# A change to a kernel

A Trainium2 kernel in Tile for eight cores. Each change is traced through the code before it is run; then its result is given, and at the end why.

## The inputs

From the reference program:

~~~python
kernel_name = 'mk_cond_resid_d4_seqx_r2_b9a6c9'
~~~

The reference program's inputs, by name, type and shape, before any split over the cores:

~~~text
x: bfloat16 [128, 128, 2048]
cond_128: bfloat16 [128, 128]
fside_S_0: bfloat16 [128]
L0_cond_weight: bfloat16 [128, 32, 9]
L0_cond_c_weight: bfloat16 [128, 128]
L1_cond_W0: bfloat16 [128, 128]
L1_cond_b0: bfloat16 [128]
L1_cond_W1: bfloat16 [128, 128]
L1_cond_b1: bfloat16 [128]
L1_cond_W2: bfloat16 [128, 8]
L1_cond_b2: bfloat16 [8]
L1_cond_weight: bfloat16 [8, 128, 128, 1]
L1_cond_bias_k: bfloat16 [8, 128]
L2_cond_W0: bfloat16 [128, 128]
L2_cond_b0: bfloat16 [128]
L2_cond_W1: bfloat16 [128, 128]
L2_cond_b1: bfloat16 [128]
L2_cond_W2: bfloat16 [128, 8]
L2_cond_b2: bfloat16 [8]
L2_cond_weight: bfloat16 [8, 128, 128, 1]
L2_cond_bias_k: bfloat16 [8, 128]
L3_cond_weight: bfloat16 [128, 32, 9]
L3_cond_c_weight: bfloat16 [128, 128]
~~~

## The kernel

This version passes the check below.

~~~python
from contextlib import ExitStack
from concourse import bass, mybir
from concourse.libnrt import ArmIdentity, get_dma_mask_from_physical
from concourse.masks import make_identity
NB = 18
NSLOT = 4
NRING = 9
NARMS = 128
L = 2048
H = L // 4
BF = mybir.dt.bfloat16
F32 = mybir.dt.float32
ACTF = mybir.ActivationFunctionType
ALU = mybir.AluOpType
AX = mybir.AxisListType
ET = mybir.EngineType
def input_shard_spec():
    return {}
def _routes():
    arms = [ArmIdentity(k, n=NARMS) for k in range(NARMS)]
    return {a.logical: a for a in arms}
def kernel(tc, ins, outs):
    nc = tc.nc
    out = outs[0]
    x = ins["x"]
    with ExitStack() as es:
        pool = es.enter_context(tc.tile_pool(name="keep", bufs=1))
        pbig = es.enter_context(tc.tile_pool(name="pbig", bufs=6, space=bass.MemoryType.PSUM))
        psml = es.enter_context(tc.tile_pool(name="psml", bufs=2, space=bass.MemoryType.PSUM))
        def ps_small(shape, dt, name):
            return psml.tile(shape, dt, name=name, tag="psml")
        def pbig_tile(name, shape=(128, H), dt=F32):
            return pbig.tile(list(shape), dt, name=name, tag="pbig")
        def sb(name, shape, dt=BF, tag=None):
            return pool.tile(shape, dt, name=name, tag=tag or name)
        def pair(name, shape, dt=BF):
            return [sb(f"{name}{i}", shape, dt) for i in range(2)]
        rbuf = sb("rbuf", [128, NSLOT, 7, L])
        o_ring = [sb(f"o{i}", [128, L]) for i in range(NRING)]
        xn = pair("xn", [128, L])
        X_t = pair("X", [128, 4, 514])
        P_t = pair("P", [128, 4, 514])
        y_t = pair("y", [128, 4, H])
        acc_t = pair("acc", [128, 128], F32)
        acc_odd = sb("acc_odd", [128, 128], F32)
        m0_t = pair("m0", [128, 128])
        m1_t = pair("m1", [128, 128])
        MT_t = pair("MT", [128, 128])
        bm_t = pair("bm", [128, 4], F32)
        ident = sb("ident", [128, 128])
        cond = sb("cond", [128, 128])
        W0 = pair("W0", [128, 128])
        W1 = pair("W1", [128, 128])
        W2 = sb("W2", [128, 2, 8])
        brow = sb("brow", [1, 5, 128])
        b2row = sb("b2row", [1, 2, 8])
        bk = sb("bk", [8, 2, 128])
        wn = pair("wn", [128, 32, 9])
        wp = pair("wp", [128, 16, 32])
        cw = pair("cw", [128, 128])
        wk = pair("wk", [128, 8, 128])
        w2T = sb("w2T", [128, 8, 128])
        Wt = pair("Wt", [128, 12, 128])
        onesb = sb("onesb", [1, 128])
        warm = sb("warm", [1, 8], F32)
        S = sb("S", [128, 4, 32])
        G = sb("G", [128, 4], F32)
        condT = sb("condT", [128, NB])
        bias = sb("bias", [128, 2, NB], F32)
        ex = sb("ex", [128, 2, NB, 8], F32)
        att = sb("att", [128, 2, NB, 8], F32)
        rs = sb("rs", [128, 2, NB], F32)
        bkT = sb("bkT", [128, 2, 8], F32)
        bv = sb("bv", [128, 2, NB], F32)
        b1v = sb("b1v", [128, NB])
        b2rep = sb("b2rep", [128, 4, NB], F32)
        dg = o_ring[NRING - 1][:].rearrange("p (i k c) -> p i k c", i=2, k=8)
        zeros = o_ring[0]
        ident_sq = ident[:, 0:128]
        def load_x(r, p):
            b = p * 2 + r if r < 2 else p * 16 + (r - 2)
            nc.sync.dma_start(out=xn[r % 2][:], in_=x[bass.ds(b, 1), :, :].rearrange("o c l -> (o c) l"))
        def load_wk(i):
            nc.sync.dma_start(
                out=wk[i][:],
                in_=ins[f"L{i + 1}_cond_weight"][:, :, :, :].rearrange("k o i u -> o k (i u)"),
            )
        phys = _routes()
        es.enter_context(tc.manual_schedule())
        nc.vector.memset(zeros[:, 0:128], 0.0)
        nc.scalar.dma_start(out=cond[:], in_=ins["cond_128"][:, :])
        nc.scalar.activation(warm[:], zeros[0:1, 0:8], ACTF.Gelu)
        nc.sync.dma_start(out=wn[0][:], in_=ins["L0_cond_weight"][:, :, :])
        pid_sp = nc.sync.partition_id()
        for i in (0, 1):
            nc.scalar.dma_start(out=W0[i][:], in_=ins[f"L{i + 1}_cond_W0"][:, :])
        for i in (0, 1):
            nc.sync.dma_start(out=W1[i][:], in_=ins[f"L{i + 1}_cond_W1"][:, :])
        for i in (0, 1):
            nc.sync.dma_start(out=W2[:, i, :], in_=ins[f"L{i + 1}_cond_W2"][:, :])
        load_x(0, pid_sp)
        for i, ln in ((0, "L0"), (1, "L3")):
            nc.sync.dma_start(out=cw[i][:], in_=ins[f"{ln}_cond_c_weight"][:, :])
        load_wk(0)
        load_wk(1)
        load_x(1, pid_sp)
        for i in (0, 1):
            nc.gpsimd.dma_start(out=brow[:, i, :], in_=ins[f"L{i + 1}_cond_b0"][:].unsqueeze(0))
        make_identity(nc, ident_sq)
        for i in (0, 1):
            nc.gpsimd.dma_start(out=brow[:, 2 + i, :], in_=ins[f"L{i + 1}_cond_b1"][:].unsqueeze(0))
        for i in (0, 1):
            nc.gpsimd.dma_start(out=b2row[:, i, :], in_=ins[f"L{i + 1}_cond_b2"][:].unsqueeze(0))
        nc.gpsimd.dma_start(out=brow[:, 4, :], in_=ins["fside_S_0"][:].unsqueeze(0))
        for i in (0, 1):
            nc.gpsimd.dma_start(out=bk[:, i, :], in_=ins[f"L{i + 1}_cond_bias_k"][:, :])
        nc.gpsimd.dma_start(out=wn[1][:], in_=ins["L3_cond_weight"][:, :, :])
        pid_v = nc.vector.partition_id()
        nc.vector.memset(onesb[:], 1.0)
        for w in wp:
            nc.vector.memset(w[:, 0:3, :], 0.0)
            nc.vector.memset(w[:, 12:16, :], 0.0)
        for P in X_t + P_t:
            nc.vector.memset(P[:, :, 0:1], 0.0)
            nc.vector.memset(P[:, :, 513:514], 0.0)
        nc.vector.memset(G[:], 0.0)
        for g in range(4):
            nc.vector.memset(G[32 * g : 32 * g + 32, g : g + 1], 1.0)
        def warm_pe(n):
            pz = ps_small([128, 128], F32, "pz")
            for _ in range(n):
                nc.tensor.matmul(pz[:], lhsT=zeros[:, 0:128], rhs=zeros[:, 0:128], start=True, stop=True)
        def evac(eng, o, i, b=None):
            if eng == "A":
                if b is None:
                    nc.scalar.copy(o, i)
                else:
                    nc.scalar.activation(o, i, ACTF.Identity, bias=b)
            elif b is None:
                nc.vector.tensor_copy(o, i)
            else:
                nc.vector.tensor_scalar(o, i, b, None, op0=ALU.add)
        def wp_fill(i, eng):
            eng.tensor_copy(wp[i][:, 3:12, :], wn[i][:].rearrange("p c t -> p t c"))
            eng.tensor_tensor(wp[i][:, 7, :], wp[i][:, 7, :], S[:, 0, :], op=ALU.add)
        def conv_weights(i, engs):
            for a in range(0, 12, 4):
                pw = pbig_tile("pw", (128, 4, 128), BF)
                for b in range(4):
                    nc.tensor.transpose(
                        pw[:, b, :],
                        wp[i][:, a + b : a + b + 4, :].rearrange("p t c -> p (t c)"),
                        ident_sq,
                    )
                evac(engs[a // 4], Wt[i][:, a : a + 4, :], pw[:])
        cwT = sb("cwT", [128, 2, 128], tag="wn0")
        def conv_bias_in():
            pc = ps_small([128, 2, 128], BF, "pc")
            for i in (0, 1):
                nc.tensor.transpose(pc[:, i, :], cw[i][:], ident_sq)
            nc.vector.tensor_copy(cwT[:], pc[:])
        def conv_bias():
            pb = ps_small([128, 2, NB], F32, "pb")
            for i in (0, 1):
                nc.tensor.matmul(pb[:, i, :], lhsT=cwT[:, i, :], rhs=condT[:], start=True, stop=False)
                nc.tensor.matmul(
                    pb[:, i, :], lhsT=brow[:, 4, :], rhs=onesb[:, 0:NB], start=False, stop=True
                )
            nc.vector.tensor_copy(bias[:], pb[:])
        def mlp(W, rhs, rows, h):
            ph = ps_small([128, 2, NB], F32, "ph")
            for i in (0, 1):
                nc.tensor.matmul(ph[:, i, :], lhsT=W[i][:], rhs=rhs(i), start=True, stop=False)
                nc.tensor.matmul(
                    ph[:, i, :], lhsT=brow[:, rows + i, :], rhs=onesb[:, 0:NB], start=False, stop=True
                )
            nc.scalar.activation(h[:], ph[:], ACTF.Gelu)
        def logits():
            lg = ps_small([128, 2, NB + 1, 8], F32, "lg")
            for i in (0, 1):
                for r in range(NB):
                    nc.tensor.matmul(
                        lg[:, i, r, :],
                        lhsT=h2[:, i, r : r + 1].broadcast_to([128, 128]),
                        rhs=W2[:, i, :],
                        start=True,
                        stop=True,
                    )
            return lg
        def logits_bias(lg):
            for i in (0, 1):
                nc.tensor.matmul(lg[:, i, NB, :], lhsT=onesb[:], rhs=b2row[:, i, :], start=True, stop=True)
        def shifted_logits(lg):
            mx = sb("mx", [128, 2, NB], F32)
            d = sb("d", [128, 2, NB, 8], F32)
            bb = sb("bb", [128, 2, 8], F32)
            nc.vector.tensor_copy(bb[:], lg[:, :, NB, :])
            nc.vector.tensor_tensor(
                d[:], lg[:, :, 0:NB, :], bb[:].unsqueeze(2).broadcast_to([128, 2, NB, 8]), op=ALU.add
            )
            nc.vector.tensor_reduce(mx[:], d[:], axis=AX.X, op=ALU.max)
            nc.vector.tensor_tensor(
                d[:], d[:], mx[:].unsqueeze(3).broadcast_to([128, 2, NB, 8]), op=ALU.subtract
            )
            return d
        def normalise():
            sm = sb("mx", [128, 2, NB], F32)
            nc.vector.tensor_reduce(sm[:], ex[:], axis=AX.X, op=ALU.add)
            nc.vector.reciprocal(rs[:], sm[:])
        def attention():
            nc.vector.tensor_tensor(
                att[:], ex[:], rs[:].unsqueeze(3).broadcast_to([128, 2, NB, 8]), op=ALU.mult
            )
        def mix_bias():
            pr = sb("pr", [128, 2, NB, 8], F32, tag="d")
            nc.vector.tensor_tensor(
                pr[:], att[:], bkT[:].unsqueeze(2).broadcast_to([128, 2, NB, 8]), op=ALU.mult
            )
            nc.vector.tensor_reduce(bv[:], pr[:], axis=AX.X, op=ALU.add)
            nc.vector.tensor_copy(b1v[:], bv[:, 0, :])
            gb = sb("gb", [128, 4, NB])
            nc.vector.tensor_tensor(
                gb[:],
                G[:].unsqueeze(2).broadcast_to([128, 4, NB]),
                bv[:, 1, :].unsqueeze(1).broadcast_to([128, 4, NB]),
                op=ALU.mult,
            )
            return gb
        def mix_bias_mm(gb):
            p4 = ps_small([128, 4, NB], F32, "p4")
            nc.tensor.matmul(p4[:], lhsT=S[:].rearrange("p a b -> p (a b)"), rhs=gb[:], start=True, stop=True)
            nc.vector.tensor_copy(b2rep[:], p4[:])
        def mats_mm(r):
            m0, m1, MT, bm = m0_t[r % 2], m1_t[r % 2], MT_t[r % 2], bm_t[r % 2]
            pm = ps_small([128, 132], F32, "pm")
            nc.tensor.matmul(pm[:, 0:128], lhsT=m0[:, 0:128], rhs=m1[:], start=True, stop=True)
            for g in range(4):
                for j in range(4):
                    nc.tensor.matmul(
                        pm[32 * j : 32 * j + 32, 128 + g : 129 + g],
                        lhsT=m1[:, 32 * g : 32 * g + 32],
                        rhs=b1v[:, r : r + 1],
                        start=True,
                        stop=True,
                    )
            nc.scalar.copy(MT[:], pm[:, 0:128])
            nc.vector.tensor_tensor(bm[:], pm[:, 128:132], b2rep[:, :, r], op=ALU.add)
        def stt_ops(r):
            ops = []
            for k in range(8):
                for i, w in ((0, wk[0]), (1, w2T)):
                    m = (m0_t, m1_t)[i][r % 2][:, 0:128]
                    acc = acc_t[i]
                    def op(i=i, k=k, w=w, m=m, acc=acc):
                        nc.vector.scalar_tensor_tensor(
                            m if k == 7 else acc[:],
                            w[:, k, :],
                            att[:, i, r, k : k + 1],
                            ident_sq if k == 0 else acc[:],
                            op0=ALU.mult,
                            op1=ALU.add,
                        )
                    ops.append(op)
            return ops
        queue = []
        def pop(n):
            for _ in range(min(n, len(queue))):
                queue.pop(0)()
        def poly_g(r, g, eng):
            ps = pbig_tile("psx")
            xv = xn[r % 2][:].rearrange("p (m j) -> p j m", j=4)
            for j in range(4):
                nc.tensor.matmul(
                    ps[32 * j : 32 * j + 32, :],
                    lhsT=ident[:, 32 * g : 32 * g + 32],
                    rhs=xv[:, j, :],
                    start=True,
                    stop=True,
                )
            evac(eng, X_t[r % 2][:, g, 1:513], ps[:])
        def conv_jp(i, r, jp, eng, lo=0, hi=H):
            src = (X_t, P_t)[i][r % 2]
            if i == 0:
                dst = y_t[r % 2][:, jp, lo:hi]
            else:
                dst = o_ring[r % NRING][:].rearrange("p (m j) -> p m j", j=4)[:, lo:hi, jp]
            ps = pbig_tile("psc")
            for s in range(3):
                for g in range(4):
                    nc.tensor.matmul(
                        ps[32 * g : 32 * g + 32, 0 : hi - lo],
                        lhsT=Wt[i][:, 4 * s - jp + 3, 32 * g : 32 * g + 32],
                        rhs=src[:, g, s + lo : s + hi],
                        start=s == 0,
                        stop=s == 2,
                    )
            evac(eng, dst, ps[:, 0 : hi - lo], bias[:, i, r : r + 1])
        def mix_g(r, g, eng, lo=0, hi=H):
            y, MT, bm = y_t[r % 2], MT_t[r % 2], bm_t[r % 2]
            ps = pbig_tile("psm")
            for j in range(4):
                nc.tensor.matmul(
                    ps[32 * j : 32 * j + 32, 0 : hi - lo],
                    lhsT=MT[:, 32 * g : 32 * g + 32],
                    rhs=y[:, j, lo:hi],
                    start=True,
                    stop=True,
                )
            evac(eng, P_t[r % 2][:, g, 1 + lo : 1 + hi], ps[:, 0 : hi - lo], bm[:, g : g + 1])
        def body(r, hi):
            for g in range(4):
                mix_g(r, g, "ADAA"[g])
                if g == 1:
                    pop(4)
            if r + 1 < hi:
                for jp in range(4):
                    conv_jp(0, r + 1, jp, "ADAA"[jp])
                    if jp == 1:
                        pop(4)
            if r + 2 < hi:
                for g in range(4):
                    poly_g(r + 2, g, "ADAA"[g])
                    if g == 1:
                        pop(4)
                if r + 4 < hi:
                    load_x(r + 4, pid)
            for jp in range(4):
                conv_jp(1, r, jp, "ADAA"[jp])
                if jp == 1:
                    pop(16)
                    if r + 1 < hi:
                        mats_mm(r + 1)
            if r + 2 < hi:
                queue.extend(stt_ops(r + 2))
        warm_pe(21)
        for g in range(4):
            q = slice(32 * g, 32 * g + 32)
            nc.vector.tensor_copy(S[q, :, :], ident[q, q].unsqueeze(1).broadcast_to([32, 4, 32]))
        wp_fill(0, nc.vector)
        pt = ps_small([128, 128], BF, "pt")
        nc.tensor.transpose(pt[:], cond[:], ident_sq)
        nc.vector.tensor_copy(condT[:, 0:2], pt[:, bass.ds(pid_v * 2, 2)])
        nc.vector.tensor_copy(condT[:, 2:NB], pt[:, bass.ds(pid_v * 16, 16)])
        warm_pe(3)
        h1 = sb("h1", [128, 2, NB])
        h2 = sb("h2", [128, 2, NB])
        conv_weights(0, "DDD")
        mlp(W0, lambda i: condT[:], 0, h1)
        warm_pe(8)
        mlp(W1, lambda i: h1[:, i, :], 2, h2)
        nc.scalar.activation(warm[:], onesb[:, 0:8], ACTF.Exp)
        lg = logits()
        warm_pe(4)
        poly_g(0, 0, "D")
        poly_g(0, 1, "A")
        logits_bias(lg)
        poly_g(0, 2, "A")
        poly_g(0, 3, "A")
        d0 = shifted_logits(lg)
        nc.scalar.activation(ex[:], d0[:], ACTF.Exp)
        conv_bias_in()
        halves = [(i, k) for i in (0, 1) for k in range(8)]
        def diag(sel, eng):
            for i, k in sel:
                e = ex[:, i, 0, k : k + 1]
                if eng == "A":
                    nc.scalar.activation(dg[:, i, k, :], ident_sq, ACTF.Copy, scale=e)
                else:
                    v = nc.vector if eng == "D" else nc.gpsimd
                    v.tensor_scalar(dg[:, i, k, :], ident_sq, e, None, op0=ALU.mult)
        diag(halves[13:16], "P")
        conv_bias()
        diag(halves[0:10], "D")
        diag(halves[10:13], "A")
        pid = nc.partition_id()
        wp_fill(1, nc.gpsimd)
        warm_pe(8)
        conv_jp(0, 0, 0, "A")
        normalise()
        tmp = o_ring[NRING - 2][:, 0:1024].rearrange("p (k c) -> p k c", k=8)
        nc.gpsimd.tensor_tensor(
            tmp, wk[0][:], ex[:, 0, 1, :].unsqueeze(2).broadcast_to([128, 8, 128]), op=ALU.mult
        )
        nc.gpsimd.tensor_tensor(tmp[:, 0:4], tmp[:, 0:4], tmp[:, 4:8], op=ALU.add)
        nc.gpsimd.tensor_tensor(tmp[:, 0:2], tmp[:, 0:2], tmp[:, 2:4], op=ALU.add)
        nc.gpsimd.tensor_tensor(acc_t[0][:], tmp[:, 0], tmp[:, 1], op=ALU.add)
        attention()
        pa = ps_small([128, 256], F32, "pa")
        for k in range(8):
            nc.tensor.matmul(pa[:, 0:128], lhsT=dg[:, 0, k, :], rhs=wk[0][:, k, :], start=k == 0, stop=k == 7)
        conv_jp(0, 0, 1, "A")
        for k in range(8):
            nc.tensor.matmul(pa[:, 128:256], lhsT=wk[1][:, k, :], rhs=dg[:, 1, k, :], start=k == 0, stop=k == 7)
        conv_jp(0, 0, 2, "A")
        for i, m in ((0, m0_t[0]), (1, m1_t[0])):
            nc.vector.scalar_tensor_tensor(
                m[:, 0:128],
                pa[:, 128 * i : 128 * i + 128],
                rs[:, i, 0:1],
                ident_sq,
                op0=ALU.mult,
                op1=ALU.add,
            )
        pk = ps_small([128, 2, 8], BF, "pk")
        for i in (0, 1):
            nc.tensor.transpose(pk[:, i, :], bk[:, i, :], ident[0:8, 0:8])
        nc.vector.tensor_copy(bkT[:], pk[:])
        gb0 = mix_bias()
        conv_jp(0, 0, 3, "A")
        mix_bias_mm(gb0)
        mats_mm(0)
        conv_weights(1, "DDD")
        mid, edge = H // 2, H // 2 + 16
        for g in range(4):
            mix_g(0, g, "ADAD"[g], 0, edge)
        for g in range(4):
            mix_g(0, g, "ADAD"[g], edge, H)
        for jp in range(4):
            conv_jp(1, 0, jp, "ADAD"[jp], 0, mid)
        for a in (0, 4):
            pw = pbig_tile("pw2", (128, 4, 128), BF)
            for b in range(4):
                nc.tensor.transpose(pw[:, b, :], wk[1][:, a + b, :], ident_sq)
            evac("AD"[a // 4], w2T[:, a : a + 4, :], pw[:])
        for jp in range(4):
            conv_jp(1, 0, jp, "ADAD"[jp], mid, H)
        load_x(2, pid)
        for g in range(4):
            poly_g(1, g, "ADAA"[g])
        nc.vector.scalar_tensor_tensor(
            m0_t[1][:, 0:128], acc_t[0][:], rs[:, 0, 1:2], ident_sq, op0=ALU.mult, op1=ALU.add
        )
        for k in range(8):
            acc = (acc_t[1], acc_odd)[k % 2]
            a1 = att[:, 1, 1, k : k + 1]
            if k == 1:
                nc.vector.tensor_scalar(acc[:], w2T[:, k, :], a1, None, op0=ALU.mult)
            else:
                nc.vector.scalar_tensor_tensor(
                    acc[:], w2T[:, k, :], a1, ident_sq if k == 0 else acc[:], op0=ALU.mult, op1=ALU.add
                )
        nc.vector.tensor_tensor(m1_t[1][:, 0:128], acc_t[1][:], acc_odd[:], op=ALU.add)
        queue.extend(stt_ops(2))
        for jp in range(4):
            conv_jp(0, 1, jp, "AAAA"[jp])
        mats_mm(1)
        for g in range(4):
            mix_g(1, g, "ADAD"[g])
        poly_g(2, 0, "A")
        for jp in range(4):
            conv_jp(1, 1, jp, "ADAD"[jp])
        for g in range(1, 4):
            poly_g(2, g, "A")
        pop(16)
        for jp in range(4):
            conv_jp(0, 2, jp, "AAAD"[jp])
        mats_mm(2)
        queue.extend(stt_ops(3))
        nsem = 7 * NSLOT + NSLOT + 1 + 7
        with tc.collective(replica_groups=[list(range(8))], shared_outs=[rbuf[:]], sems=nsem) as cc:
            recv = [cc.sems[7 * k : 7 * k + 7] for k in range(NSLOT)]
            credit = cc.sems[7 * NSLOT : 8 * NSLOT]
            done = cc.sems[8 * NSLOT]
            early = cc.sems[8 * NSLOT + 1 :]
            cols = [slice(0, L // 2), slice(L // 2, L)]
            def parts(r):
                if r == 0:
                    return [(cols[0], early), (cols[1], recv[0])]
                return [(slice(0, L), recv[r % NSLOT])]
            def exchange(lo, hi):
                for arm in tc.SwitchCoreId(engines=[ET.Pool, ET.SP], n=NARMS):
                    rank = arm.logical % 8
                    base = arm.logical - rank
                    root = phys[base]
                    if rank != 0:
                        mask = get_dma_mask_from_physical(int(arm), int(root))
                        for r in range(lo, hi):
                            s = r % NSLOT
                            if r >= NSLOT:
                                cc.wait_inc(credit[s], 1, block_collective=True)
                            for c, sems in parts(r):
                                cc.remote_dma(
                                    rbuf[:, s, rank - 1, c],
                                    o_ring[r % NRING][:, c],
                                    remote_sem=sems[rank - 1],
                                    pid=root.pa.pnc,
                                    routing_id=root.pa.rid,
                                    dma_engine_mask=mask,
                                )
                        continue
                    peers = [phys[base + p] for p in range(1, 8)]
                    incs = [bin(get_dma_mask_from_physical(int(q), int(arm))).count("1") for q in peers]
                    sent = 0
                    for r in range(lo, hi):
                        s = r % NSLOT
                        for c, sems in parts(r):
                            if r < 2:
                                nc.sync.dma_start(out=out[r, :, c], in_=o_ring[r][:, c])
                            for p in range(1, 8):
                                b = 2 * p + r if r < 2 else 16 * p + r - 2
                                cc.wait_inc(sems[p - 1], incs[p - 1], acquire=[rbuf[:, s, p - 1, c]])
                                nc.sync.dma_start(out=out[b, :, c], in_=rbuf[:, s, p - 1, c])
                        if r + NSLOT < NB:
                            for p, q in enumerate(peers):
                                m = get_dma_mask_from_physical(int(arm), int(q))
                                cc.remote_sem_update(
                                    credit[s],
                                    pid=q.pa.pnc,
                                    routing_id=q.pa.rid,
                                    dma_engine_mask=m & -m,
                                    release=[rbuf[:, s, p, :]],
                                    local_sem=done,
                                )
                                sent += 1
                    if sent:
                        cc.wait_inc(done, sent, block_collective=True)
            cut = NRING
            with tc.If(pid > 0):
                load_x(3, pid)
                load_x(4, pid)
                for g in range(4):
                    poly_g(3, g, "ADAD"[g])
                load_x(5, pid)
                for r in range(2, cut):
                    body(r, NB)
            exchange(0, cut)
            with tc.If(pid > 0):
                for r in range(cut, NB):
                    body(r, NB)
            exchange(cut, NB)
~~~

## The check

Each version is built for the chip and then run in the instruction-level simulator with its race detector on. The run must end, and the outputs must be finite and agree with the reference within bounds. A version can fail by a data race, a semaphore race, a deadlock, NaN or inf, wrong values, a read of memory that it has not written, or a refusal by the build. The simulator fills memory that was never written with NaN and refuses most reads of bytes that still belong to an earlier tile. Tile gives a tile its slot at its first write; tiles of one tag take their slots in the order in which the code first writes them, while other ready work may be reordered; a deadlock over slots is found when the kernel is built. The race detector takes semaphore waits and drains, with what follows from them, as order. Queue order serves between TensorE's matmuls and transposes, except in the row-tile case below; on another engine it does not order a compute instruction's write after an earlier compute instruction's read, whatever the distance. It also counts as data races, when nothing orders them, two engines on one PSUM bank and 32-partition quadrant, reads included; two matmuls from different row tiles of one tiling mode into one bank and quadrant; and two Pool instructions in which different Q7 cores both read or both write the same 16 partitions, the cores being counted from each operand's start partition. A wait on an engine's compute instruction covers its earlier compute instructions. Most reads of SBUF or PSUM bytes last written under another tensor's name are refused, padding included.

## Change 1, to the kernel above

~~~diff
--- before.py
+++ after.py
@@ -54,24 +54,25 @@
         W2 = sb("W2", [128, 2, 8])
         brow = sb("brow", [1, 5, 128])
         b2row = sb("b2row", [1, 2, 8])
-        bk = sb("bk", [8, 2, 128])
+        bk = sb("bk", [16, 2, 128])
         wn = pair("wn", [128, 32, 9])
         wp = pair("wp", [128, 16, 32])
         cw = pair("cw", [128, 128])
         wk = pair("wk", [128, 8, 128])
         w2T = sb("w2T", [128, 8, 128])
         Wt = pair("Wt", [128, 12, 128])
-        onesb = sb("onesb", [1, 128])
+        onesb = sb("onesb", [16, 128])
         warm = sb("warm", [1, 8], F32)
         S = sb("S", [128, 4, 32])
         G = sb("G", [128, 4], F32)
         condT = sb("condT", [128, NB])
         bias = sb("bias", [128, 2, NB], F32)
-        ex = sb("ex", [128, 2, NB, 8], F32)
+        ex = sb("ex", [128, 2, 2, 8], F32)
         att = sb("att", [128, 2, NB, 8], F32)
-        rs = sb("rs", [128, 2, NB], F32)
+        rs = sb("rs", [128, 2, 2], F32)
         bkT = sb("bkT", [128, 2, 8], F32)
-        bv = sb("bv", [128, 2, NB], F32)
+        NR = NB - 2
+        bv = sb("bv", [128, 2, 2], F32)
         b1v = sb("b1v", [128, NB])
         b2rep = sb("b2rep", [128, 4, NB], F32)
         dg = o_ring[NRING - 1][:].rearrange("p (i k c) -> p i k c", i=2, k=8)
@@ -113,10 +114,11 @@
             nc.gpsimd.dma_start(out=b2row[:, i, :], in_=ins[f"L{i + 1}_cond_b2"][:].unsqueeze(0))
         nc.gpsimd.dma_start(out=brow[:, 4, :], in_=ins["fside_S_0"][:].unsqueeze(0))
         for i in (0, 1):
-            nc.gpsimd.dma_start(out=bk[:, i, :], in_=ins[f"L{i + 1}_cond_bias_k"][:, :])
+            nc.gpsimd.dma_start(out=bk[8 * i : 8 * i + 8, i, :], in_=ins[f"L{i + 1}_cond_bias_k"][:, :])
         nc.gpsimd.dma_start(out=wn[1][:], in_=ins["L3_cond_weight"][:, :, :])
         pid_v = nc.vector.partition_id()
         nc.vector.memset(onesb[:], 1.0)
+        nc.vector.memset(bk[:], 0.0)
         for w in wp:
             nc.vector.memset(w[:, 0:3, :], 0.0)
             nc.vector.memset(w[:, 12:16, :], 0.0)
@@ -164,7 +166,7 @@
             for i in (0, 1):
                 nc.tensor.matmul(pb[:, i, :], lhsT=cwT[:, i, :], rhs=condT[:], start=True, stop=False)
                 nc.tensor.matmul(
-                    pb[:, i, :], lhsT=brow[:, 4, :], rhs=onesb[:, 0:NB], start=False, stop=True
+                    pb[:, i, :], lhsT=brow[:, 4, :], rhs=onesb[0:1, 0:NB], start=False, stop=True
                 )
             nc.vector.tensor_copy(bias[:], pb[:])
         def mlp(W, rhs, rows, h):
@@ -172,64 +174,99 @@
             for i in (0, 1):
                 nc.tensor.matmul(ph[:, i, :], lhsT=W[i][:], rhs=rhs(i), start=True, stop=False)
                 nc.tensor.matmul(
-                    ph[:, i, :], lhsT=brow[:, rows + i, :], rhs=onesb[:, 0:NB], start=False, stop=True
+                    ph[:, i, :], lhsT=brow[:, rows + i, :], rhs=onesb[0:1, 0:NB], start=False, stop=True
                 )
             nc.scalar.activation(h[:], ph[:], ACTF.Gelu)
-        def logits():
-            lg = ps_small([128, 2, NB + 1, 8], F32, "lg")
-            for i in (0, 1):
-                for r in range(NB):
-                    nc.tensor.matmul(
-                        lg[:, i, r, :],
-                        lhsT=h2[:, i, r : r + 1].broadcast_to([128, 128]),
-                        rhs=W2[:, i, :],
-                        start=True,
-                        stop=True,
-                    )
-            return lg
-        def logits_bias(lg):
-            for i in (0, 1):
-                nc.tensor.matmul(lg[:, i, NB, :], lhsT=onesb[:], rhs=b2row[:, i, :], start=True, stop=True)
-        def shifted_logits(lg):
-            mx = sb("mx", [128, 2, NB], F32)
-            d = sb("d", [128, 2, NB, 8], F32)
+        def softmax_first(lg):
+            v = lg[:, 0:48].rearrange("p (i r k) -> p i r k", i=2, r=3)
+            mx = sb("mx", [128, 2, 2], F32)
+            d = sb("d", [128, 2, 2, 8], F32)
             bb = sb("bb", [128, 2, 8], F32)
-            nc.vector.tensor_copy(bb[:], lg[:, :, NB, :])
+            nc.vector.tensor_copy(bb[:], v[:, :, 2, :])
             nc.vector.tensor_tensor(
-                d[:], lg[:, :, 0:NB, :], bb[:].unsqueeze(2).broadcast_to([128, 2, NB, 8]), op=ALU.add
+                d[:], v[:, :, 0:2, :], bb[:].unsqueeze(2).broadcast_to([128, 2, 2, 8]), op=ALU.add
             )
             nc.vector.tensor_reduce(mx[:], d[:], axis=AX.X, op=ALU.max)
             nc.vector.tensor_tensor(
-                d[:], d[:], mx[:].unsqueeze(3).broadcast_to([128, 2, NB, 8]), op=ALU.subtract
-            )
-            return d
-        def normalise():
-            sm = sb("mx", [128, 2, NB], F32)
-            nc.vector.tensor_reduce(sm[:], ex[:], axis=AX.X, op=ALU.add)
+                d[:], d[:], mx[:].unsqueeze(3).broadcast_to([128, 2, 2, 8]), op=ALU.subtract
+            )
+            nc.scalar.activation(ex[:, :, 0:2, :], d[:], ACTF.Exp)
+        def normalise_first():
+            sm = sb("sm", [128, 2, 2], F32, tag="mx")
+            nc.vector.tensor_reduce(sm[:], ex[:, :, 0:2, :], axis=AX.X, op=ALU.add)
             nc.vector.reciprocal(rs[:], sm[:])
-        def attention():
             nc.vector.tensor_tensor(
-                att[:], ex[:], rs[:].unsqueeze(3).broadcast_to([128, 2, NB, 8]), op=ALU.mult
-            )
-        def mix_bias():
-            pr = sb("pr", [128, 2, NB, 8], F32, tag="d")
+                att[:, :, 0:2, :],
+                ex[:, :, 0:2, :],
+                rs[:].unsqueeze(3).broadcast_to([128, 2, 2, 8]),
+                op=ALU.mult,
+            )
+        def mix_bias_first():
+            pr = sb("pr", [128, 2, 2, 8], F32, tag="d")
             nc.vector.tensor_tensor(
-                pr[:], att[:], bkT[:].unsqueeze(2).broadcast_to([128, 2, NB, 8]), op=ALU.mult
-            )
-            nc.vector.tensor_reduce(bv[:], pr[:], axis=AX.X, op=ALU.add)
-            nc.vector.tensor_copy(b1v[:], bv[:, 0, :])
-            gb = sb("gb", [128, 4, NB])
+                pr[:],
+                att[:, :, 0:2, :],
+                bkT[:].unsqueeze(2).broadcast_to([128, 2, 2, 8]),
+                op=ALU.mult,
+            )
+            nc.vector.tensor_reduce(bv[:, :, 0:2], pr[:], axis=AX.X, op=ALU.add)
+            return mix_bias_rows(bv[:], 0, 2)
+        def mix_bias_rows(src, r0, n):
+            nc.vector.tensor_copy(b1v[:, r0 : r0 + n], src[:, 0, :])
+            gb = sb(f"gb{r0}", [128, 4, n])
             nc.vector.tensor_tensor(
                 gb[:],
-                G[:].unsqueeze(2).broadcast_to([128, 4, NB]),
-                bv[:, 1, :].unsqueeze(1).broadcast_to([128, 4, NB]),
+                G[:].unsqueeze(2).broadcast_to([128, 4, n]),
+                src[:, 1, :].unsqueeze(1).broadcast_to([128, 4, n]),
                 op=ALU.mult,
             )
             return gb
-        def mix_bias_mm(gb):
-            p4 = ps_small([128, 4, NB], F32, "p4")
+        def mix_bias_mm(gb, r0, n):
+            p4 = ps_small([128, 4, n], F32, "p4")
             nc.tensor.matmul(p4[:], lhsT=S[:].rearrange("p a b -> p (a b)"), rhs=gb[:], start=True, stop=True)
-            nc.vector.tensor_copy(b2rep[:], p4[:])
+            nc.vector.tensor_copy(b2rep[:, :, r0 : r0 + n], p4[:])
+        def logits_rest(lg):
+            for i in (0, 1):
+                o = lg[0:NR, 48 + 8 * i : 56 + 8 * i]
+                nc.tensor.matmul(o, lhsT=h2[:, i, 2:NB], rhs=W2[:, i, :], start=True, stop=False)
+                nc.tensor.matmul(o, lhsT=onesb[0:1, 0:NR], rhs=b2row[:, i, :], start=False, stop=True)
+        aT = sb("aT", [NR, 2, 8])
+        def softmax_rest(lg):
+            v = lg[0:NR, 48:64].rearrange("p (i k) -> p i k", i=2)
+            mx = sb("mxr", [NR, 2], F32)
+            d = sb("dr", [NR, 2, 8], F32)
+            nc.vector.tensor_reduce(mx[:], v, axis=AX.X, op=ALU.max)
+            nc.vector.tensor_tensor(d[:], v, mx[:].unsqueeze(2).broadcast_to([NR, 2, 8]), op=ALU.subtract)
+            nc.scalar.activation(d[:], d[:], ACTF.Exp)
+            return d
+        def normalise_rest(d):
+            sm = sb("smr", [NR, 2], F32, tag="mxr")
+            nc.vector.tensor_reduce(sm[:], d[:], axis=AX.X, op=ALU.add)
+            rc = sb("rcr", [NR, 2], F32)
+            nc.vector.reciprocal(rc[:], sm[:])
+            nc.vector.tensor_tensor(aT[:], d[:], rc[:].unsqueeze(2).broadcast_to([NR, 2, 8]), op=ALU.mult)
+            big = sb("big", [NR, 2, NR, 8])
+            nc.vector.tensor_tensor(
+                big[:],
+                aT[:].unsqueeze(2).broadcast_to([NR, 2, NR, 8]),
+                ident[0:NR, 0:NR].unsqueeze(1).unsqueeze(3).broadcast_to([NR, 2, NR, 8]),
+                op=ALU.mult,
+            )
+            return big
+        def spread_rest(big):
+            prep = ps_small([128, 2, NR, 8], F32, "prep")
+            nc.tensor.matmul(prep[:], lhsT=onesb[0:NR, :], rhs=big[:], start=True, stop=True)
+            nc.vector.tensor_copy(att[:, :, 2:NB, :], prep[:])
+            pat = ps_small([16, NR], BF, "pat")
+            nc.tensor.transpose(pat[:], aT[:].rearrange("p i k -> p (i k)"), ident[0:NR, 0:NR])
+            atT = sb("atT", [16, NR])
+            nc.vector.tensor_copy(atT[:], pat[:])
+            return atT
+        def mix_bias_rest(atT):
+            pbv = ps_small([128, 2, NR], F32, "pbv")
+            for i in (0, 1):
+                nc.tensor.matmul(pbv[:, i, :], lhsT=bk[:, i, :], rhs=atT[:], start=True, stop=True)
+            return mix_bias_rows(pbv[:], 2, NR)
         def mats_mm(r):
             m0, m1, MT, bm = m0_t[r % 2], m1_t[r % 2], MT_t[r % 2], bm_t[r % 2]
             pm = ps_small([128, 132], F32, "pm")
@@ -307,29 +344,36 @@
                     stop=True,
                 )
             evac(eng, P_t[r % 2][:, g, 1 + lo : 1 + hi], ps[:, 0 : hi - lo], bm[:, g : g + 1])
-        def body(r, hi):
+        def body(r, hi, lead=False):
+            def out_conv():
+                for jp in range(4):
+                    conv_jp(1, r, jp, "ADAA"[jp])
+                    if jp == 1 and r + 1 < hi and not lead:
+                        pop(16)
+                        mats_mm(r + 1)
             for g in range(4):
                 mix_g(r, g, "ADAA"[g])
                 if g == 1:
                     pop(4)
+            if lead:
+                out_conv()
             if r + 1 < hi:
                 for jp in range(4):
                     conv_jp(0, r + 1, jp, "ADAA"[jp])
                     if jp == 1:
-                        pop(4)
+                        pop(5)
             if r + 2 < hi:
                 for g in range(4):
                     poly_g(r + 2, g, "ADAA"[g])
                     if g == 1:
-                        pop(4)
+                        pop(16)
                 if r + 4 < hi:
                     load_x(r + 4, pid)
-            for jp in range(4):
-                conv_jp(1, r, jp, "ADAA"[jp])
-                if jp == 1:
-                    pop(16)
-                    if r + 1 < hi:
-                        mats_mm(r + 1)
+            if lead:
+                pop(16)
+                mats_mm(r + 1)
+            else:
+                out_conv()
             if r + 2 < hi:
                 queue.extend(stt_ops(r + 2))
         warm_pe(21)
@@ -348,17 +392,29 @@
         mlp(W0, lambda i: condT[:], 0, h1)
         warm_pe(8)
         mlp(W1, lambda i: h1[:, i, :], 2, h2)
-        nc.scalar.activation(warm[:], onesb[:, 0:8], ACTF.Exp)
-        lg = logits()
-        warm_pe(4)
-        poly_g(0, 0, "D")
+        nc.scalar.activation(warm[:], onesb[0:1, 0:8], ACTF.Exp)
+        lg = ps_small([128, 64], F32, "lg")
+        first = lg[:, 0:48].rearrange("p (i r k) -> p i r k", i=2, r=3)
+        for i in (0, 1):
+            for r in (0, 1):
+                nc.tensor.matmul(
+                    first[:, i, r, :],
+                    lhsT=h2[:, i, r : r + 1].broadcast_to([128, 128]),
+                    rhs=W2[:, i, :],
+                    start=True,
+                    stop=True,
+                )
+        warm_pe(6)
+        poly_g(0, 0, "A")
         poly_g(0, 1, "A")
-        logits_bias(lg)
-        poly_g(0, 2, "A")
+        for i in (0, 1):
+            nc.tensor.matmul(first[:, i, 2, :], lhsT=onesb[0:1, :], rhs=b2row[:, i, :], start=True, stop=True)
+        softmax_first(lg)
+        poly_g(0, 2, "D")
         poly_g(0, 3, "A")
-        d0 = shifted_logits(lg)
-        nc.scalar.activation(ex[:], d0[:], ACTF.Exp)
         conv_bias_in()
+        logits_rest(lg)
+        dr = softmax_rest(lg)
         halves = [(i, k) for i in (0, 1) for k in range(8)]
         def diag(sel, eng):
             for i, k in sel:
@@ -369,14 +425,15 @@
                     v = nc.vector if eng == "D" else nc.gpsimd
                     v.tensor_scalar(dg[:, i, k, :], ident_sq, e, None, op0=ALU.mult)
         diag(halves[13:16], "P")
+        diag(halves[0:8], "D")
+        diag(halves[10:13], "A")
+        conv_jp(0, 0, 0, "A")
         conv_bias()
-        diag(halves[0:10], "D")
-        diag(halves[10:13], "A")
+        diag(halves[8:10], "D")
         pid = nc.partition_id()
         wp_fill(1, nc.gpsimd)
-        warm_pe(8)
-        conv_jp(0, 0, 0, "A")
-        normalise()
+        conv_jp(0, 0, 1, "A")
+        normalise_first()
         tmp = o_ring[NRING - 2][:, 0:1024].rearrange("p (k c) -> p k c", k=8)
         nc.gpsimd.tensor_tensor(
             tmp, wk[0][:], ex[:, 0, 1, :].unsqueeze(2).broadcast_to([128, 8, 128]), op=ALU.mult
@@ -384,14 +441,15 @@
         nc.gpsimd.tensor_tensor(tmp[:, 0:4], tmp[:, 0:4], tmp[:, 4:8], op=ALU.add)
         nc.gpsimd.tensor_tensor(tmp[:, 0:2], tmp[:, 0:2], tmp[:, 2:4], op=ALU.add)
         nc.gpsimd.tensor_tensor(acc_t[0][:], tmp[:, 0], tmp[:, 1], op=ALU.add)
-        attention()
         pa = ps_small([128, 256], F32, "pa")
         for k in range(8):
             nc.tensor.matmul(pa[:, 0:128], lhsT=dg[:, 0, k, :], rhs=wk[0][:, k, :], start=k == 0, stop=k == 7)
-        conv_jp(0, 0, 1, "A")
         for k in range(8):
             nc.tensor.matmul(pa[:, 128:256], lhsT=wk[1][:, k, :], rhs=dg[:, 1, k, :], start=k == 0, stop=k == 7)
-        conv_jp(0, 0, 2, "A")
+        pk = ps_small([128, 16], F32, "pk")
+        for i in (0, 1):
+            nc.tensor.matmul(pk[:], lhsT=bk[:, i, :], rhs=ident[0:16, 0:16], start=i == 0, stop=i == 1)
+        nc.vector.tensor_copy(bkT[:], pk[:].rearrange("p (i k) -> p i k", i=2))
         for i, m in ((0, m0_t[0]), (1, m1_t[0])):
             nc.vector.scalar_tensor_tensor(
                 m[:, 0:128],
@@ -401,15 +459,13 @@
                 op0=ALU.mult,
                 op1=ALU.add,
             )
-        pk = ps_small([128, 2, 8], BF, "pk")
-        for i in (0, 1):
-            nc.tensor.transpose(pk[:, i, :], bk[:, i, :], ident[0:8, 0:8])
-        nc.vector.tensor_copy(bkT[:], pk[:])
-        gb0 = mix_bias()
+        gb0 = mix_bias_first()
+        conv_jp(0, 0, 2, "A")
+        mix_bias_mm(gb0, 0, 2)
+        mats_mm(0)
         conv_jp(0, 0, 3, "A")
-        mix_bias_mm(gb0)
-        mats_mm(0)
         conv_weights(1, "DDD")
+        big = normalise_rest(dr)
         mid, edge = H // 2, H // 2 + 16
         for g in range(4):
             mix_g(0, g, "ADAD"[g], 0, edge)
@@ -422,11 +478,12 @@
             for b in range(4):
                 nc.tensor.transpose(pw[:, b, :], wk[1][:, a + b, :], ident_sq)
             evac("AD"[a // 4], w2T[:, a : a + 4, :], pw[:])
+        for g in range(4):
+            poly_g(1, g, "ADAD"[g])
         for jp in range(4):
             conv_jp(1, 0, jp, "ADAD"[jp], mid, H)
         load_x(2, pid)
-        for g in range(4):
-            poly_g(1, g, "ADAA"[g])
+        atT = spread_rest(big)
         nc.vector.scalar_tensor_tensor(
             m0_t[1][:, 0:128], acc_t[0][:], rs[:, 0, 1:2], ident_sq, op0=ALU.mult, op1=ALU.add
         )
@@ -440,21 +497,27 @@
                     acc[:], w2T[:, k, :], a1, ident_sq if k == 0 else acc[:], op0=ALU.mult, op1=ALU.add
                 )
         nc.vector.tensor_tensor(m1_t[1][:, 0:128], acc_t[1][:], acc_odd[:], op=ALU.add)
+        for jp in range(3):
+            conv_jp(0, 1, jp, "A")
+        mats_mm(1)
+        conv_jp(0, 1, 3, "A")
+        gb2 = mix_bias_rest(atT)
+        mix_bias_mm(gb2, 2, NR)
         queue.extend(stt_ops(2))
-        for jp in range(4):
-            conv_jp(0, 1, jp, "AAAA"[jp])
-        mats_mm(1)
         for g in range(4):
             mix_g(1, g, "ADAD"[g])
-        poly_g(2, 0, "A")
+        pop(6)
+        for g in range(4):
+            poly_g(2, g, "A")
         for jp in range(4):
             conv_jp(1, 1, jp, "ADAD"[jp])
-        for g in range(1, 4):
-            poly_g(2, g, "A")
-        pop(16)
+            if jp == 1:
+                pop(2)
+        pop(8)
         for jp in range(4):
             conv_jp(0, 2, jp, "AAAD"[jp])
-        mats_mm(2)
+            if jp == 2:
+                mats_mm(2)
         queue.extend(stt_ops(3))
         nsem = 7 * NSLOT + NSLOT + 1 + 7
         with tc.collective(replica_groups=[list(range(8))], shared_outs=[rbuf[:]], sems=nsem) as cc:
@@ -522,7 +585,7 @@
                     poly_g(3, g, "ADAD"[g])
                 load_x(5, pid)
                 for r in range(2, cut):
-                    body(r, NB)
+                    body(r, NB, lead=r == 2)
             exchange(0, cut)
             with tc.If(pid > 0):
                 for r in range(cut, NB):
~~~

### Trace

1. Hunks in order.
 - Tiles: `bk` grows to 16 partitions, `onesb` to 16; `ex`, `rs`, `bv` shrink to two rows; `NR = 16`.
 - Loads: `bk` DMAs go to rows 8i..8i+7, and a Vector memset of `bk` is added.
 - `conv_bias`, `mlp`: `onesb[0:1, ...]`.
 - Softmax and bias helpers are split into "first" (rows 0, 1 replicated on 128 partitions) and "rest" (16 rows on partitions). New tiles include `aT`, `mxr`, `dr`, `rcr`, `big`, `atT`, `gb0`, `gb2`; new `psml` tiles are `prep`, `pat`, `pbv`; `lg` becomes [128, 64].
 - `body`: `lead` option, and pops of 4, 5, 16.
 - Prologue: `lg` matmuls inlined; `diag`, `conv_jp(0, 0, 0)` and `conv_bias` reordered; `pk` becomes two accumulating matmuls.
 - Later prologue: `poly_g(1, ...)`, `mats_mm` and the pops move; `body(..., lead=r == 2)`.

2. Tiles and the `bk` load. The code writes `nc.gpsimd.dma_start(out=bk[8 * i : 8 * i + 8, i, :], ...)` for i = 0, 1, and later `nc.vector.memset(bk[:], 0.0)`. Do these overlap? Yes: the memset covers all 16 partitions and both i. Tile takes dependencies from the order of the code, so the memset is the later writer and waits for both DMAs. It leaves zeros in every element. `pk` and `pbv` are therefore built from zeros, so `bkT`, `b1v` and `b2rep` become zero. The mixed bias is lost, which means wrong values unless the drawn `cond_bias_k` inputs are themselves zero or tiny; the inputs are not printed. A finding of kind F, to be ranked.

3. `onesb[0:1, 0:NB]` pairs with one-partition `brow`, so K = 1 on both operands. `onesb[0:NR, :]` pairs with 16-partition `big`. The memset writes all 16 rows. Legal.

4. Shrunk tiles. Reads left are `ex[:, :, 0:2, :]`, `ex[:, i, 0, k]`, `ex[:, 0, 1, :]`, `rs[:]`, `rs[:, 0, 1:2]`, `rs[:, i, 0:1]` and `bv` rows 0, 1. Does anything index row 2 or above? `stt_ops` reads `att`, which keeps NB rows. No access is out of bounds.

5. `lg`. Columns 0..47 are (i, r, k) with r = 0, 1 and the bias at 2; each is a single `start=True, stop=True` matmul. `logits_rest` writes partitions 0..15, columns 48..55 and 56..63, each as a start/stop pair. Does the `start` clear damage an open group? The Trainium skill's PSUM page says it clears the bits, not the data, over the bank's written quadrants. The first columns are already finished, and group i = 0 ends before i = 1 begins. The data stands. PE writes beside Vector reads in that bank belong to one tile, and Tile serializes them by bank.

6. `psml` slots (two). Sequence: `lg`, `pz` from `warm_pe(6)`, `pc`, then `logits_rest` into the still live `lg`, then `pb`. Does `pc` need the slot of `lg`? Slots come from a free pool. `pz` has no reader and ends with its matmuls, so `pc` can take its slot. `pb` then follows the copy of `pc` or the last read of `lg`. Later `pa` and `pk` live together; `p4` follows the copy of `pk`. No cycle shows.

7. Prologue order around the convolution bias. The new lines run `diag(halves[13:16], "P")`, `diag(halves[0:8], "D")`, `diag(halves[10:13], "A")`, `conv_jp(0, 0, 0, "A")`, `conv_bias()`. What does `conv_jp(0, 0, 0, "A")` read? Its inputs are `Wt[0]` (written by `conv_weights(0, "DDD")`) and `X_t[0]` (four `poly_g(0, g, ...)` and the edge memsets), all earlier. Its last line is `evac(eng, dst, ps[:, 0 : hi - lo], bias[:, i, r : r + 1])`, which on "A" is `nc.scalar.activation(o, i, ACTF.Identity, bias=b)` with `bias[:, 0, 0:1]`.

8. Who writes `bias` before that? The tile comes from `sb("bias", [128, 2, NB], F32)` with its own tag. Its only writer in the printed code is `nc.vector.tensor_copy(bias[:], pb[:])` inside `conv_bias`. That function is called once, on the line after this `conv_jp`. No memset touches `bias`, and `conv_bias_in` writes only `pc` and `cwT`.

 In the earlier version `conv_bias()` preceded `conv_jp(0, 0, 0, "A")`, with the diag blocks and `warm_pe(8)` between. The change swaps the two.

9. Could a reordering save it? A dependency goes from a write to a read that the code places later. Here the read is placed first, so Tile can at most make the copy into `bias` wait for the activation, never the reverse. At the read the tile has had no first write, so it does not even hold a slot. The kernel also runs under `tc.manual_schedule()`, whose details are not printed, but no edge exists that would pull the write ahead. The bytes read were never written. If the read went through, the fill would be NaN and spread into `y_t[0]`, but the unwritten read is met first.

10. Remaining places. The rest softmax: `dr` [16, 2, 8] gets subtract, Exp, sum and reciprocal, then `aT`. `big[r', i, r, k]` is aT times the identity, and a ones matmul of K = 16 gives `att[:, :, 2:NB, :]`, 256 fp32 columns in one bank. The transpose of `aT` to `pat` is bf16 [16, 16], an even unit-step run. Each op reading PSUM has one PSUM tensor input: `pbv` meets SBUF `G` in the `gb` product. These are sound.

11. Queue counts. `stt_ops(2)` has 16 ops; pops of 6, 2 and 8 give 16 before `mats_mm(2)` at jp == 2. `queue.extend(stt_ops(2))` comes after `spread_rest` has written `att`, and `mix_bias_mm(gb2, 2, NR)` has filled `b2rep` by then. In `body(2, lead=True)` pops of 4, 5 and up to 16 drain `stt_ops(3)` before `mats_mm(3)`. In the others the queue is empty before `out_conv` calls `mats_mm(r + 1)`. At r = 17 neither mats nor pops have work. These close.

12. The exchange and its semaphores are untouched; from row 2 on, the ring slots `r % NRING` are written by the same bodies, only earlier inside body 2.

13. Ranking. The read of `bias` ahead of its sole writer is certain on every schedule and comes in the prologue, whether it is refused at build or at run. The zeroing of `bk` would show only in compared outputs, after the run. The forecast is a refused read of memory never written, met at the evacuation of `conv_jp(0, 0, 0, "A")`.

Verdict before the run: it reads memory that it has not written, or goes out of bounds (chance of passing: 3 in 100).

### Result

The version read memory that it had not written, or went out of bounds.

~~~text
concourse.bass_interp.WorkerFailure: Worker process crashed during simulation: 1 (exit code 1), 2 (exit code 1), 3 (exit code 1), 4 (exit code 1), 5 (exit code 1), 6 (exit code 1), 7 (exit code 1), 8 (exit code 1)
Worker 1 raised RuntimeError: Attempt to read data for sbuf tensor bias_158 (id: 61) accessed memory that's uninitialized
(The other workers' errors are in this exception's `raised`, and on stderr.)
~~~

## Trying a fix

Steps 7 to 9 found it: `bias_158` is the tile `bias`, read by `conv_jp(0, 0, 0, "A")` before `conv_bias()` writes it. The repair swaps those calls. Step 2's late memset of `bk` is the same ordering slip, so it moves ahead of the two loads.

~~~diff
--- before.py
+++ after.py
@@ -113,4 +113,5 @@
         for i in (0, 1):
             nc.gpsimd.dma_start(out=b2row[:, i, :], in_=ins[f"L{i + 1}_cond_b2"][:].unsqueeze(0))
+        nc.vector.memset(bk[:], 0.0)
         nc.gpsimd.dma_start(out=brow[:, 4, :], in_=ins["fside_S_0"][:].unsqueeze(0))
         for i in (0, 1):
@@ -119,5 +120,4 @@
         pid_v = nc.vector.partition_id()
         nc.vector.memset(onesb[:], 1.0)
-        nc.vector.memset(bk[:], 0.0)
         for w in wp:
             nc.vector.memset(w[:, 0:3, :], 0.0)
@@ -428,6 +428,6 @@
         diag(halves[0:8], "D")
         diag(halves[10:13], "A")
+        conv_bias()
         conv_jp(0, 0, 0, "A")
-        conv_bias()
         diag(halves[8:10], "D")
         pid = nc.partition_id()
~~~

`bias` is now complete before its first reader, and `bk` keeps its loaded rows with zeros elsewhere, as `pk` and `pbv` need. No tile is added, and `pb` still follows `pc` in the two `psml` slots. The loads of `bk` now wait for a Vector memset that waits for nothing of theirs. The risk left is a fault in the new softmax path, or bf16 rounding in `aT`, which the crash hid; a pass is likely. Chance of passing: 85 in 100.

The patched version passed the check.

The pass confirms that the two moves together leave no fault that the check sees; the patched version was not run on a chip. The swap cures the reported read. It gives up the change's placing of the matmuls of `conv_jp(0, 0, 0, "A")` ahead of those of `conv_bias()`. The `bk` move mends the one other misplaced write that the code shows, but no run tested it alone.

## Why change 1 failed

Of the writes, Tile makes a read wait only for those that the code places before it, and the simulator refuses most reads of memory never written, an activation's bias operand included. The second rule comes from the stated check, the order from the code.

Before the change, `conv_bias()` stood ahead of `conv_jp(0, 0, 0, "A")`.

A chip would be harmed as well: the activation would add whatever bytes the tile's memory held to `y_t[0]`, giving a wrong result (not run).

The `bk` memset falls under the rule for two writes: the later one in the code stands, so a clearing placed after the loads erases them. What zeroed bias keys would have done to the outputs was not run.

The trace in hindsight. Steps 7 to 9 decided it, and they hold.

Step 8 is loose: in the earlier version `diag(halves[13:16], "P")` came before `conv_bias()`, so only the other two diag blocks stood between it and `conv_jp(0, 0, 0, "A")`, with `pid = nc.partition_id()`, `wp_fill(1, nc.gpsimd)` and `warm_pe(8)`. Step 13 left open whether the build or the run would refuse the read; the message comes from the simulation.

Recounted: pops 6 + 2 + 8 = 16; `prep` has 2 × 16 × 8 = 256 columns; `lg` has 64. Step 2's memset fault is real in the code and mended in the patched version, but its numerical effect is not shown. Step 9 left `tc.manual_schedule()` open; the message shows that it supplied no earlier write. The pass bears out steps 6, 10 and 11, whose slots, softmax and queue counts the patch left as they were.

To carry over. When a change moves a call across another, list every tile that each helper reads on any of its lines, such as a bias operand of an evacuation, and check that the writes it needs still come earlier; check likewise that a new clearing memset precedes the loads it shares bytes with.
